# A change to a kernel

A Trainium2 kernel in raw Bass. Each change is traced through the code before it is run; then its result is given, and at the end why.

## The inputs

From the reference program:

~~~python
kernel_name = 'mk_dlrm_tower_d1_rec_r8_c48d35'
~~~

The reference program's inputs, by name, type and shape:

~~~text
dense_ctx: float32 [1024, 16]
ids: int32 [1024, 39]
tbl_0: float32 [125000, 16]
tbl_1: float32 [1250, 16]
tbl_2: float32 [1000, 16]
tbl_3: float32 [1250, 16]
tbl_4: float32 [125000, 16]
tbl_5: float32 [12500, 16]
tbl_6: float32 [1250, 16]
tbl_7: float32 [125000, 16]
tbl_8: float32 [1000, 16]
tbl_9: float32 [1250, 16]
tbl_10: float32 [12500, 16]
tbl_11: float32 [1000, 16]
tbl_12: float32 [125000, 16]
tbl_13: float32 [125000, 16]
tbl_14: float32 [1250, 16]
tbl_15: float32 [12500, 16]
tbl_16: float32 [1000, 16]
tbl_17: float32 [125000, 16]
tbl_18: float32 [1250, 16]
tbl_19: float32 [1000, 16]
tbl_20: float32 [12500, 16]
tbl_21: float32 [125000, 16]
tbl_22: float32 [1250, 16]
tbl_23: float32 [1000, 16]
tbl_24: float32 [125000, 16]
tbl_25: float32 [12500, 16]
tbl_26: float32 [1250, 16]
tbl_27: float32 [1250, 16]
tbl_28: float32 [12500, 16]
tbl_29: float32 [12500, 16]
tbl_30: float32 [12500, 16]
tbl_31: float32 [1250, 16]
tbl_32: float32 [1000, 16]
tbl_33: float32 [125000, 16]
tbl_34: float32 [125000, 16]
tbl_35: float32 [125000, 16]
tbl_36: float32 [1250, 16]
tbl_37: float32 [12500, 16]
tbl_38: float32 [125000, 16]
W_top1: float32 [400, 512]
b_top1: float32 [512]
W_top2: float32 [512, 256]
b_top2: float32 [256]
W_top3: float32 [256, 1]
L0_rec_W0: float32 [128, 1521]
L0_rec_b0: float32 [128]
L0_rec_W1: float32 [128, 4992]
L0_rec_b1: float32 [128]
L0_rec_W2: float32 [128, 4992]
L0_rec_b2: float32 [128]
~~~

## The kernel

This version passes the check below.

~~~python
from contextlib import ExitStack
import concourse.bass as bass
from concourse import mybir
F32 = mybir.dt.float32
F32R = mybir.dt.float32r
I32 = mybir.dt.int32
ALU = mybir.AluOpType
ACT = mybir.ActivationFunctionType
AX = mybir.AxisListType
P = 128
B, F, D, H = 1024, 39, 16, 128
N_CIN = 3
DENSE = 16
TOP1, TOP2 = 512, 256
BLOCK_ROWS = 128
BLOCKS = B // BLOCK_ROWS
BLOCK_COLS = BLOCK_ROWS * D
CHUNKS = 4
CHUNK = BLOCK_COLS // CHUNKS
TILES = BLOCK_COLS // P
TPC = TILES // CHUNKS
TILE_ROWS = P // D
COPIES = 3
PAIRS = COPIES * F
UNITS = -(-(F // 2 + 1) // COPIES)
JB = 4
BANKS = -(-F // JB)
T_RING = 5
Z_RING = 4
A_RING = 4
JOIN_AT = (4, 5)
J1 = F + 1
JPAD = 40
ACT_BANKS = (0, 2, 4, 6, 8)
PAIR_AT = 5
FIELDS_OF = [min(JB, F - JB * q) for q in range(BANKS)]
DVE_BANKS = tuple(q for q in range(BANKS) if q not in ACT_BANKS)
DVE_UNITS = sum(FIELDS_OF[q] for q in DVE_BANKS)
GP_ADDS = {2: 6, 3: 7, 4: 9}
GP_STEPS = len(GP_ADDS) + 1
DVE_LOW = tuple(range(1, UNITS, 2))
DIAG_RING = 2 * TPC
ETR = 4
L2_FROM, L2_SLOTS, L2_EACH = 11, 13, 3
SLOTS = TILES * BANKS
CHUNK_SLOTS = TPC * BANKS
STEP = 3
Z_AT, Z_HI_AT, Z_LO_AT, SUM_AT = 3, 6, 7, 13
X0_TURN_AT, X0_T_AT, X1_HI_AT, X1_LO_AT = 3, 5, 32, 33
TURN_AT = [2 * CHUNK_SLOTS + x for x in (23, 26, 29, 32)]
GATHER_FROM, GATHER_STEP = 3 * CHUNK_SLOTS + 1, 3
GATHERS_FIRST = -(-(SLOTS - GATHER_FROM) // GATHER_STEP)
def dve_units_before(q):
    return sum(FIELDS_OF[x] for x in DVE_BANKS if x < q)
def low_part_count(chunk, t):
    return (UNITS // 2 if t in DVE_LOW else UNITS - UNITS // 2) * chunk + t // 2 + 1
def act_banks_before(q):
    return sum(1 for x in ACT_BANKS if x < q)
def cin_tower(nc, ids, dense_t, w0_fwd, w0_rev, w1, w2, b0, b1_rows, b2, ident, mask,
              w_top1, w_top1_dense, b_top1, w_top2, b_top2, w_top3, out, tables):
    with ExitStack() as ctx:
        def sb(name, shape, dt=F32):
            return ctx.enter_context(nc.sbuf_tensor(name, shape, dt))
        def bank(name):
            return ctx.enter_context(nc.psum_tensor(name, [P, 512], F32))
        def sem(name):
            return ctx.enter_context(nc.semaphore(name))
        w1_hi = sb("w1_hi", [P, F * H], F32R)
        w1_lo = sb("w1_lo", [P, F * H], F32R)
        w2_sb = sb("w2_sb", [P, F, H])
        w0_hi = sb("w0_hi", [PAIRS, UNITS, H], F32R)
        w0_lo = sb("w0_lo", [PAIRS, UNITS, H], F32R)
        ident_sb = sb("ident_sb", [P, P])
        b0_sb = sb("b0_sb", [P, 1])
        b1_sb = sb("b1_sb", [P, H])
        b2_sb = sb("b2_sb", [P, 1])
        b0_d = sb("b0_d", [P, 1])
        b2_d = sb("b2_d", [P, 1])
        wt1_dense = sb("wt1_dense", [DENSE, TOP1])
        wt3 = sb("wt3", [P, TOP2 // P])
        bt1 = sb("bt1", [P, TOP1 // P])
        bt2 = sb("bt2", [P, TOP2 // P])
        ids_cur = sb("ids_cur", [P, F], I32)
        emb = sb("emb", [P, F * D])
        x0 = sb("x0", [2 * F, BLOCK_COLS])
        x0_copies = sb("x0_copies", [PAIRS, 2, CHUNK])
        x0_shifted = sb("x0_shifted", [PAIRS, A_RING, CHUNK])
        x0_t = sb("x0_t", [P, TILES, JPAD])
        z = sb("z", [PAIRS, Z_RING, CHUNK])
        z_hi = sb("z_hi", [PAIRS, Z_RING, CHUNK], F32R)
        z_lo = sb("z_lo", [PAIRS, Z_RING, CHUNK], F32R)
        x1_hi = sb("x1_hi", [P, BLOCK_COLS], F32R)
        x1_lo = sb("x1_lo", [P, BLOCK_COLS], F32R)
        prod = sb("prod", [P, 2, len(ACT_BANKS), JB * H])
        gp_sum = sb("gp_sum", [P, 2, 2, H])
        dve_sum = sb("dve_sum", [P, 2, 2, H])
        x2 = sb("x2", [P, 4, H])
        x0_diag = sb("x0_diag", [P, DIAG_RING, TILE_ROWS, JPAD])
        y_sb = sb("y_sb", [P, JPAD, BLOCK_ROWS])
        feat = sb("feat", [P, N_CIN, B])
        dense = x0_shifted[0:DENSE, 0:B // CHUNK, :].rearrange("p a n -> p (a n)")
        even = prod[:, 0].rearrange("p a n -> p (a n)")
        wt1 = even[:, 0:N_CIN * TOP1].rearrange("p (n m) -> p n m", n=N_CIN)
        wt2 = even[:, N_CIN * TOP1:N_CIN * TOP1 + TOP1 // P * TOP2].rearrange("p (n m) -> p n m", n=TOP1 // P)
        w2_flat = w2_sb[:, :, :].rearrange("p j h -> p (j h)")
        h1 = w2_flat[:, 0:4 * 512].rearrange("p (m n) -> p m n", m=TOP1 // P)
        h2 = w2_flat[:, 4 * 512:6 * 512].rearrange("p (m n) -> p m n", m=TOP2 // P)
        y_out = w2_flat[0:1, 6 * 512:6 * 512 + B]
        w1_raw = y_sb[:, 0:F, :].rearrange("p j h -> p (j h)")
        raw = prod[:, :, :, :].rearrange("p a b c -> p (a b c)")
        n_w0 = UNITS * H
        w0_fwd_raw = raw[0:PAIRS, 0:n_w0]
        w0_rev_raw = raw[0:PAIRS, n_w0:2 * n_w0]
        ps_t = [bank(f"ps_t{i}") for i in range(T_RING)]
        ps_turn = bank("ps_turn")
        ps_x1 = bank("ps_x1")
        ps_y = bank("ps_y")
        consts_in = sem("consts_in")
        mask_in = sem("mask_in")
        w0_in = sem("w0_in")
        w1_in = sem("w1_in")
        w2_in = sem("w2_in")
        top_in = sem("top_in")
        ids_in = sem("ids_in")
        emb_in = sem("emb_in")
        out_done = sem("out_done")
        w0_folded = sem("w0_folded")
        w0_split = sem("w0_split")
        w1_hi_set = sem("w1_hi_set")
        w1_split = sem("w1_split")
        bias_scaled = sem("bias_scaled")
        emb_turned = sem("emb_turned")
        x0_set = sem("x0_set")
        x0_twice = sem("x0_twice")
        copies_in = [sem(f"copies_in{i}") for i in range(2)]
        shifted_in = [sem(f"shifted_in{i}") for i in range(A_RING)]
        x0_turned = sem("x0_turned")
        x0_t_set = sem("x0_t_set")
        z_set = sem("z_set")
        z_hi_set = sem("z_hi_set")
        z_lo_gp = sem("z_lo_gp")
        z_lo_dve = sem("z_lo_dve")
        z_used = sem("z_used")
        x1_hi_set = sem("x1_hi_set")
        x1_done = sem("x1_done")
        bank_done = sem("bank_done")
        dve_steps = sem("dve_steps")
        act_scaled = sem("act_scaled")
        pairs_added = sem("pairs_added")
        gp_steps = sem("gp_steps")
        joined = sem("joined")
        diag_in = [sem(f"diag_in{i}") for i in range(2)]
        y_done = sem("y_done")
        y_set = sem("y_set")
        l2_done = sem("l2_done")
        l1_feat_set = sem("l1_feat_set")
        l2_feat_set = sem("l2_feat_set")
        feat0_done = sem("feat0_done")
        top_mm = sem("top_mm")
        top_act = sem("top_act")
        block = ctx.enter_context(nc.Block())
        def z_lo_set(t):
            return z_lo_dve if t in DVE_LOW else z_lo_gp
        def ring_before(chunk, t):
            return (chunk, t - Z_RING) if t >= Z_RING else (chunk - 1, t - Z_RING + UNITS)
        def position(s, q):
            return s * BANKS + q
        def layer0_at(p):
            c = p // CHUNK_SLOTS + 1
            return c // CHUNKS, c % CHUNKS, p % CHUNK_SLOTS
        @block.sync
        def _(sp):
            sp.dma_start(ids_cur[:, :], ids[0]).then_inc(ids_in, 16)
            sp.dma_start(ident_sb[:, :], ident).then_inc(consts_in, 16)
            for i in range(DIAG_RING):
                sp.dma_start(x0_diag[:, i], mask).then_inc(mask_in, 16)
            sp.dma_start(b0_sb[:, :], b0).then_inc(consts_in, 16)
            sp.dma_start(b1_sb[:, :], b1_rows).then_inc(consts_in, 16)
            sp.dma_start(b2_sb[:, :], b2).then_inc(consts_in, 16)
            sp.dma_start(w0_fwd_raw, w0_fwd).then_inc(w0_in, 16)
            sp.dma_start(w0_rev_raw, w0_rev).then_inc(w0_in, 16)
            sp.dma_start(w1_raw, w1).then_inc(w1_in, 16)
            sp.dma_start(w2_sb[:, :, :], w2).then_inc(w2_in, 16)
            for t, d in ((wt1_dense[:, :], w_top1_dense), (bt1[:, :], b_top1), (bt2[:, :], b_top2),
                         (wt3[:, :], w_top3)):
                sp.dma_start(t, d).then_inc(top_in, 16)
            def next_ids(k):
                sp.wait_ge(emb_in, 16 * F * k)
                src = ids[k] if isinstance(k, int) else ids[bass.ds(k, 1)].rearrange("a p f -> (a p) f")
                sp.dma_start(ids_cur[:, :], src).then_inc(ids_in, 16)
            def diagonal(k, c):
                chunk = CHUNKS * k + c
                sp.wait_ge(x0_t_set, chunk + 1)
                sp.nop(nofuse=True)
                if not (isinstance(chunk, int) and chunk < 2):
                    sp.wait_ge(y_done, TPC * (chunk - 1))
                for r in range(TILE_ROWS):
                    rows = slice(D * r, D * r + D)
                    sp.dma_start(x0_diag[rows, TPC * (c % 2):TPC * (c % 2 + 1), r, 0:F],
                                 x0_t[rows, TPC * c:TPC * (c + 1), 0:F]).then_inc(diag_in[c % 2], 16)
            def shift(k, c, t):
                n = UNITS * (CHUNKS * k + c) + t
                place = (UNITS * c + t) % A_RING
                if not (isinstance(n, int) and n < A_RING):
                    sp.wait_ge(z_set, n - A_RING + 1)
                for g in range(COPIES):
                    by = min(COPIES * t + g, F // 2)
                    sp.dma_start(x0_shifted[F * g:F * (g + 1), place, :],
                                 x0[by:by + F, CHUNK * c:CHUNK * (c + 1)]).then_inc(shifted_in[place], 16)
            def chunk_inputs(k, c):
                chunk = CHUNKS * k + c
                if c == 0:
                    sp.wait_ge(x0_set, ETR * (k + 1))
                    sp.dma_start(x0[F:2 * F, :], x0[0:F, :]).then_inc(x0_twice, 16)
                if not (isinstance(chunk, int) and chunk < 2):
                    sp.wait_ge(x0_turned, chunk - 1)
                    sp.nop(nofuse=True)
                    sp.wait_ge(z_set, UNITS * (chunk - 1))
                for g in range(COPIES):
                    sp.dma_start(x0_copies[F * g:F * (g + 1), c % 2, :],
                                 x0[0:F, CHUNK * c:CHUNK * (c + 1)]).then_inc(copies_in[c % 2], 16)
                if c == 0:
                    sp.wait_ge(x0_twice, 16 * (k + 1))
                    sp.nop(nofuse=True)
                for t in range(A_RING + 1):
                    shift(k, c, t)
                diagonal(k, c)
                for t in range(A_RING + 1, UNITS):
                    shift(k, c, t)
            next_ids(1)
            sp.wait_ge(mask_in, 16 * DIAG_RING)
            for c in range(CHUNKS):
                chunk_inputs(0, c)
            next_ids(2)
            chunk_inputs(1, 0)
            with sp.Fori(1, BLOCKS - 2) as k:
                for c in range(1, CHUNKS):
                    chunk_inputs(k, c)
                next_ids(k + 2)
                chunk_inputs(k + 1, 0)
            for c in range(1, CHUNKS):
                chunk_inputs(BLOCKS - 2, c)
            for c in range(CHUNKS):
                chunk_inputs(BLOCKS - 1, c)
            sp.wait_ge(z_set, UNITS * CHUNKS * BLOCKS)
            sp.dma_start(dense, dense_t).then_inc(top_in, 16)
            sp.wait_ge(gp_steps, GP_STEPS * (TILES * BLOCKS - 1))
            sp.dma_start(wt1, w_top1).then_inc(top_in, 16)
            sp.dma_start(wt2, w_top2).then_inc(top_in, 16)
            sp.wait_ge(top_act, 2 * 7)
            sp.dma_start(out.rearrange("b a -> a b"), y_out[:, :]).then_inc(out_done, 16)
            sp.wait_ge(out_done, 16)
        @block.gpsimd
        def _(gp):
            def gather(f):
                gp.indirect_dma_start(emb[:, D * f:D * f + D], None, tables[f],
                                      bass.IndirectOffsetOnAxis(ap=ids_cur[:, f:f + 1], axis=0)).then_inc(emb_in, 16)
            def layer0(k, c, u):
                t, r = divmod(u - Z_LO_AT, STEP)
                if r == 0 and 0 <= t < UNITS and t not in DVE_LOW:
                    n = (k * CHUNKS + c) * UNITS + t
                    b = (c * UNITS + t) % Z_RING
                    gp.wait_ge(z_hi_set, n + 1)
                    if not (isinstance(n, int) and n < Z_RING):
                        gp.wait_ge(z_used, n - Z_RING + 1)
                    gp.tensor_tensor(z_lo[:, b, :], z[:, b, :], z_hi[:, b, :].bitcast(F32),
                                     ALU.subtract).then_inc(z_lo_gp, 1)
            def block_of(k, first, prepares, gathers):
                for p in range(SLOTS):
                    s, q = divmod(p, BANKS)
                    g = TILES * k + s
                    pair = prod[:, s % 2]
                    for x, n in enumerate(GP_ADDS):
                        if q != GP_ADDS[n]:
                            continue
                        if x == 0:
                            gp.wait_ge(pairs_added, g + 1)
                        else:
                            gp.wait_ge(gp_steps, GP_STEPS * g + x)
                            gp.wait_ge(act_scaled, len(ACT_BANKS) * g + n + 1)
                        gp.tensor_tensor(pair[:, 0, :], pair[:, 0, :], pair[:, n, :], ALU.add).then_inc(gp_steps, 1)
                        if x == len(GP_ADDS) - 1:
                            gp.wait_ge(gp_steps, GP_STEPS * g + x + 1)
                            if s >= 2 or not first:
                                gp.wait_ge(joined, 2 * (g - 1))
                            gp.tensor_tensor(gp_sum[:, s % 2].rearrange("p a h -> p (a h)"), pair[:, 0, 0:2 * H],
                                             pair[:, 0, 2 * H:4 * H], ALU.add).then_inc(gp_steps, 1)
                    ahead, c, u = layer0_at(p)
                    if ahead == 0 or prepares:
                        layer0(k + ahead, c, u)
                    f, r = divmod(p - GATHER_FROM, GATHER_STEP)
                    if gathers and r == 0 and f >= 0:
                        if f == 0:
                            gp.wait_ge(emb_turned, ETR * (k + 2))
                            gp.wait_ge(ids_in, 16 * (k + 3))
                            gp.nop(nofuse=True)
                        gather(f)
                    f, r = divmod(p, GATHER_STEP)
                    if prepares and r == 0 and f + GATHERS_FIRST < F:
                        if f == 0:
                            gp.nop(nofuse=True)
                        gather(f + GATHERS_FIRST)
            gp.wait_ge(ids_in, 16)
            for f in range(F):
                gather(f)
            for u in range(CHUNK_SLOTS):
                layer0(0, 0, u)
            gp.wait_ge(emb_turned, ETR)
            gp.wait_ge(ids_in, 16 * 2)
            for f in range(GATHERS_FIRST):
                gather(f)
            block_of(0, True, True, True)
            with gp.Fori(1, BLOCKS - 2) as k:
                block_of(k, False, True, True)
            block_of(BLOCKS - 2, False, True, False)
            block_of(BLOCKS - 1, False, False, False)
        @block.scalar
        def _(act):
            def turned(k, r):
                if r == 0 and not (isinstance(k, int) and k == 0):
                    act.wait_ge(z_set, UNITS * CHUNKS * k)
                act.wait_ge(emb_turned, ETR * k + r + 1)
                act.activation(
                    x0[0:F, :].rearrange("p (b d) -> p d b", d=D)[:, 4 * r:4 * r + 4, :],
                    ps_turn[0:F, :].rearrange("p (d b) -> p d b", d=4), ACT.Copy).then_inc(x0_set, 1)
            def layer0(k, c, u):
                chunk = CHUNKS * k + c
                cols = slice(c * CHUNK, (c + 1) * CHUNK)
                known = isinstance(chunk, int)
                if u == X0_T_AT:
                    act.wait_ge(x0_turned, chunk + 1)
                    if not (known and chunk < CHUNKS):
                        act.wait_ge(dve_steps, DVE_UNITS * TPC * (chunk - CHUNKS + 1))
                        act.wait_ge(diag_in[c % 2], 16 * TILE_ROWS * (2 * k + c // 2 - 1))
                    act.activation(
                        x0_t[:, TPC * c:TPC * (c + 1), 0:F],
                        ps_turn[:, :].rearrange("p (t j) -> p t j", t=TPC)[:, :, 0:F],
                        ACT.Copy).then_inc(x0_t_set, 1)
                t, r = divmod(u - Z_HI_AT, STEP)
                if r == 0 and 0 <= t < UNITS:
                    n = UNITS * chunk + t
                    b = (c * UNITS + t) % Z_RING
                    act.wait_ge(z_set, n + 1)
                    if not (known and n < Z_RING):
                        act.wait_ge(z_used, n - Z_RING + 1)
                        was, tw = ring_before(chunk, t)
                        act.wait_ge(z_lo_set(tw), low_part_count(was, tw))
                    act.activation(z_hi[:, b, :], z[:, b, :], ACT.Copy).then_inc(z_hi_set, 1)
                if u == X1_HI_AT:
                    act.wait_ge(z_used, UNITS * (chunk + 1))
                    if not (known and chunk < CHUNKS):
                        act.wait_ge(bank_done, BANKS * TPC * (chunk - CHUNKS + 1))
                    act.activation(x1_hi[:, cols], ps_x1[:, :], ACT.Identity,
                                   bias=b0_sb[:, 0:1]).then_inc(x1_hi_set, 1)
            def store_y(k, s):
                act.wait_ge(y_done, TILES * k + s + 1)
                act.activation(y_sb[:, :, TILE_ROWS * s:TILE_ROWS * (s + 1)],
                               ps_y[:, 0:TILE_ROWS * JPAD].rearrange("p (b j) -> p j b", j=JPAD),
                               ACT.Copy).then_inc(y_set, 1)
            def cin_features(k):
                act.wait_ge(l2_done, k + 1)
                act.activation(feat[:, 1, bass.ds(BLOCK_ROWS * k, BLOCK_ROWS)], y_sb[:, F, :],
                               ACT.Copy).then_inc(l1_feat_set, 1)
                act.activation(feat[:, 2, bass.ds(BLOCK_ROWS * k, BLOCK_ROWS)], ps_y[:, 0:BLOCK_ROWS],
                               ACT.Identity, bias=b2_d[:, 0:1]).then_inc(l2_feat_set, 1)
            def block_of(k, first, prepares):
                for p in range(SLOTS):
                    s, q = divmod(p, BANKS)
                    g = TILES * k + s
                    if q in ACT_BANKS:
                        n = ACT_BANKS.index(q)
                        if n == 0 and (s >= 2 or not first):
                            act.wait_ge(gp_steps, GP_STEPS * (g - 1))
                        act.wait_ge(bank_done, BANKS * g + q + 1)
                        for x in range(JB):
                            j = JB * q + x
                            ins = act.activation(prod[:, s % 2, n, H * x:H * (x + 1)],
                                                 ps_t[(BANKS * s + q) % T_RING][:, H * x:H * (x + 1)],
                                                 ACT.Copy, scale=x0_t[:, s, j:j + 1])
                        ins.then_inc(act_scaled, 1)
                    if p == position(0, 9) and not first:
                        store_y(k - 1, TILES - 1)
                    if p == position(2, 4) and not first:
                        cin_features(k - 1)
                    if p == position(2, 8):
                        if not first:
                            act.wait_ge(l1_feat_set, k)
                        store_y(k, 0)
                    if p == position(3, 1):
                        store_y(k, 1)
                    if q == 9 and s >= 3:
                        store_y(k, s - 1)
                    ahead, c, u = layer0_at(p)
                    if ahead == 0 or prepares:
                        layer0(k + ahead, c, u)
                    if prepares and p - 2 in TURN_AT:
                        turned(k + 1, TURN_AT.index(p - 2))
            act.wait_ge(w0_in, 16 * 2)
            act.wait_ge(w0_folded, 1)
            act.activation(w0_hi[:, :, :].rearrange("p t h -> p (t h)"), w0_fwd_raw, ACT.Copy).then_inc(w0_split, 1)
            act.wait_ge(consts_in, 16 * 4)
            act.activation(b0_d[:, :], b0_sb[:, :], ACT.Copy, scale=float(D)).then_inc(bias_scaled, 1)
            act.activation(b2_d[:, :], b2_sb[:, :], ACT.Copy, scale=float(D)).then_inc(bias_scaled, 1)
            act.wait_ge(w1_in, 16)
            act.activation(w1_hi[:, :], w1_raw, ACT.Copy).then_inc(w1_hi_set, 1)
            act.wait_ge(bias_scaled, 2)
            for r in range(ETR):
                turned(0, r)
            for u in range(CHUNK_SLOTS):
                layer0(0, 0, u)
            act.wait_ge(w1_split, 1)
            act.wait_ge(w0_split, 2)
            block_of(0, True, True)
            with act.Fori(1, BLOCKS - 1) as k:
                block_of(k, False, True)
            block_of(BLOCKS - 1, False, False)
            store_y(BLOCKS - 1, TILES - 1)
            cin_features(BLOCKS - 1)
            for half in range(2):
                for m in range(TOP1 // P):
                    act.wait_ge(top_mm, 7 * half + m + 1)
                    if m == 0 and half == 1:
                        act.wait_ge(top_mm, 6)
                    act.activation(h1[:, m, :], ps_t[m][:, :], ACT.Relu, bias=bt1[:, m:m + 1]).then_inc(top_act, 1)
                for m in range(TOP2 // P):
                    act.wait_ge(top_mm, 7 * half + 5 + m)
                    act.activation(h2[:, m, :], (ps_turn, ps_x1)[m][:, :], ACT.Relu,
                                   bias=bt2[:, m:m + 1]).then_inc(top_act, 1)
                act.wait_ge(top_mm, 7 * half + 7)
                act.activation(y_out[:, 512 * half:512 * half + 512], ps_y[0:1, :], ACT.Copy).then_inc(top_act, 1)
        @block.vector
        def _(dve):
            def layer0(k, c, u):
                chunk = CHUNKS * k + c
                cols = slice(c * CHUNK, (c + 1) * CHUNK)
                known = isinstance(chunk, int)
                t, r = divmod(u - Z_AT, STEP)
                if r == 0 and 0 <= t < UNITS:
                    n = UNITS * chunk + t
                    b = (c * UNITS + t) % Z_RING
                    if t == 0:
                        dve.wait_ge(copies_in[c % 2], 16 * COPIES * (2 * k + c // 2 + 1))
                    if not (known and n < Z_RING):
                        was, tw = ring_before(chunk, t)
                        dve.wait_ge(z_lo_set(tw), low_part_count(was, tw))
                    place = (UNITS * c + t) % A_RING
                    fills = UNITS * CHUNKS // A_RING * k + (UNITS * c + t) // A_RING + 1
                    dve.wait_ge(shifted_in[place], 16 * COPIES * fills)
                    dve.tensor_tensor(z[:, b, :], x0_shifted[:, place, :], x0_copies[:, c % 2, :],
                                      ALU.mult).then_inc(z_set, 1)
                t, r = divmod(u - Z_LO_AT, STEP)
                if r == 0 and t in DVE_LOW:
                    n = UNITS * chunk + t
                    b = (c * UNITS + t) % Z_RING
                    dve.wait_ge(z_hi_set, n + 1)
                    if not (known and n < Z_RING):
                        dve.wait_ge(z_used, n - Z_RING + 1)
                    dve.tensor_tensor(z_lo[:, b, :], z[:, b, :], z_hi[:, b, :].bitcast(F32),
                                      ALU.subtract).then_inc(z_lo_dve, 1)
                if u == X1_LO_AT:
                    dve.wait_ge(x1_hi_set, chunk + 1)
                    dve.scalar_tensor_tensor(x1_lo[:, cols], ps_x1[:, :], b0_sb[:, 0:1], x1_hi[:, cols].bitcast(F32),
                                             ALU.add, ALU.subtract).then_inc(x1_done, 1)
                    dve.tensor_reduce(feat[:, 0, bass.ds(BLOCK_ROWS * k + CHUNK // D * c, CHUNK // D)],
                                      ps_x1[:, :].rearrange("p (b d) -> p b d", d=D), AX.X,
                                      ALU.add).then_inc(x1_done, 1)
            def join(k, s, step, early):
                g = TILES * k + s
                mine = dve_sum[:, s % 2].rearrange("p a h -> p (a h)")
                if step == 0:
                    dve.wait_ge(gp_steps, GP_STEPS * (g + 1))
                    dve.wait_ge(dve_steps, DVE_UNITS * (g + 1))
                    dve.tensor_tensor(mine, mine, gp_sum[:, s % 2].rearrange("p a h -> p (a h)"),
                                      ALU.add).then_inc(joined, 1)
                else:
                    dve.wait_ge(joined, 2 * g + 1)
                    if not early:
                        dve.wait_ge(y_done, g - 3)
                    dve.tensor_tensor(x2[:, s % 4, :], dve_sum[:, s % 2, 0, :], dve_sum[:, s % 2, 1, :],
                                      ALU.add).then_inc(joined, 1)
            def block_of(k, first, prepares):
                for p in range(SLOTS):
                    s, q = divmod(p, BANKS)
                    g = TILES * k + s
                    if q in DVE_BANKS:
                        if q == DVE_BANKS[0] and s % TPC == 0:
                            dve.wait_ge(x0_t_set, CHUNKS * k + s // TPC + 1)
                        for x in range(FIELDS_OF[q]):
                            n = dve_units_before(q) + x
                            j = JB * q + x
                            mine = dve_sum[:, s % 2, n % 2, :]
                            t_j = ps_t[(BANKS * s + q) % T_RING][:, H * x:H * (x + 1)]
                            if n >= 2:
                                dve.wait_ge(dve_steps, DVE_UNITS * g + n - 1)
                            elif n == 0 and (s >= 2 or not first):
                                dve.wait_ge(joined, 2 * (g - 1))
                            if x == 0:
                                dve.wait_ge(bank_done, BANKS * g + q + 1)
                            if n == 1:
                                dve.tensor_scalar(mine, t_j, x0_t[:, s, j:j + 1], None, ALU.mult).then_inc(dve_steps, 1)
                            else:
                                dve.scalar_tensor_tensor(mine, t_j, x0_t[:, s, j:j + 1], b1_sb[:, :] if n == 0 else mine,
                                                         ALU.mult, ALU.add).then_inc(dve_steps, 1)
                    if q == PAIR_AT:
                        dve.wait_ge(act_scaled, len(ACT_BANKS) * g + 3)
                        dve.tensor_tensor(prod[:, s % 2, 2, :], prod[:, s % 2, 2, :], prod[:, s % 2, 1, :],
                                          ALU.add).then_inc(pairs_added, 1)
                    if q in JOIN_AT and s > 0:
                        join(k, s - 1, JOIN_AT.index(q), first and s - 1 < 4)
                    if q in JOIN_AT and s == 0 and not first:
                        join(k - 1, TILES - 1, JOIN_AT.index(q), False)
                    ahead, c, u = layer0_at(p)
                    if ahead == 0 or prepares:
                        layer0(k + ahead, c, u)
            dve.wait_ge(w0_in, 16 * 2)
            dve.tensor_tensor(w0_fwd_raw, w0_fwd_raw, w0_rev_raw, ALU.add).then_inc(w0_folded, 1)
            dve.wait_ge(w0_split, 1)
            dve.tensor_tensor(w0_lo[:, :, :].rearrange("p t h -> p (t h)"), w0_fwd_raw,
                              w0_hi[:, :, :].rearrange("p t h -> p (t h)").bitcast(F32),
                              ALU.subtract).then_inc(w0_split, 1)
            dve.wait_ge(w1_hi_set, 1)
            dve.tensor_tensor(w1_lo[:, :], w1_raw, w1_hi[:, :].bitcast(F32), ALU.subtract).then_inc(w1_split, 1)
            dve.wait_ge(consts_in, 16 * 4)
            for u in range(CHUNK_SLOTS):
                layer0(0, 0, u)
            block_of(0, True, True)
            with dve.Fori(1, BLOCKS - 1) as k:
                block_of(k, False, True)
            block_of(BLOCKS - 1, False, False)
            join(BLOCKS - 1, TILES - 1, 0, False)
            join(BLOCKS - 1, TILES - 1, 1, False)
            dve.wait_ge(x1_done, 2 * CHUNKS * BLOCKS)
            dve.wait_ge(bias_scaled, 2)
            dve.tensor_scalar(feat[:, 0, :], feat[:, 0, :], b0_d[:, 0:1], None, ALU.add).then_inc(feat0_done, 1)
        @block.tensor
        def _(pe):
            def turn(k, r):
                if r == 0:
                    if not (isinstance(k, int) and k == 0):
                        pe.wait_ge(x0_t_set, CHUNKS * k)
                    pe.wait_ge(emb_in, 16 * F * (k + 1))
                else:
                    pe.wait_ge(x0_set, ETR * k + r)
                pe.nop(nofuse=True)
                for x in range(4):
                    ins = pe.transpose(ps_turn[0:F, BLOCK_ROWS * x:BLOCK_ROWS * (x + 1)],
                                       emb[:, :].rearrange("p (j d) -> p d j", d=D)[:, 4 * r + x, :],
                                       ident_sb[:, :])
                ins.then_inc(emb_turned, 1)
            def layer0(k, c, u):
                chunk = CHUNKS * k + c
                known = isinstance(chunk, int)
                if u == X0_TURN_AT:
                    if c == 0:
                        pe.wait_ge(x0_set, ETR * (k + 1))
                    else:
                        pe.wait_ge(x0_t_set, chunk)
                    pe.wait_ge(copies_in[c % 2], 16 * COPIES * (2 * k + c // 2 + 1))
                    for t in range(TPC):
                        ins = pe.transpose(ps_turn[:, P * t:P * t + PAIRS], x0_copies[:, c % 2, P * t:P * (t + 1)],
                                           ident_sb[0:PAIRS, 0:PAIRS])
                    ins.then_inc(x0_turned, 1)
                t, r = divmod(u - SUM_AT, STEP)
                if r == 0 and 0 <= t < UNITS:
                    n = UNITS * chunk + t
                    b = (c * UNITS + t) % Z_RING
                    if t == 0 and not (known and chunk == 0):
                        pe.wait_ge(x1_done, 2 * chunk)
                    pe.wait_ge(z_lo_set(t), low_part_count(chunk, t))
                    pe.matmul(ps_x1[:, :], w0_hi[:, t, :], z_hi[:, b, :], start=(t == 0), stop=False)
                    pe.matmul(ps_x1[:, :], w0_lo[:, t, :], z_hi[:, b, :], start=False, stop=False)
                    pe.matmul(ps_x1[:, :], w0_hi[:, t, :], z_lo[:, b, :], start=False,
                              stop=(t == UNITS - 1)).then_inc(z_used, 1)
            def sum_over_d(k, s):
                g = TILES * k + s
                c = s // TPC
                if s % TPC == 0:
                    pe.wait_ge(diag_in[c % 2], 16 * TILE_ROWS * (2 * k + c // 2 + 1))
                if s > 0:
                    pe.wait_ge(y_set, g)
                elif not (isinstance(k, int) and k == 0):
                    pe.wait_ge(l2_feat_set, k)
                pe.wait_ge(joined, 2 * (g + 1))
                pe.matmul(ps_y[:, 0:TILE_ROWS * JPAD], x2[:, s % 4, :],
                          x0_diag[:, s % DIAG_RING].rearrange("p b j -> p (b j)"), start=True, stop=True).then_inc(y_done, 1)
            def layer2(k, j):
                if j == 0:
                    pe.wait_ge(y_set, TILES * (k + 1))
                ins = pe.matmul(ps_y[:, 0:BLOCK_ROWS], w2_sb[:, j, :], y_sb[:, j, :], start=(j == 0), stop=(j == F - 1))
                if j == F - 1:
                    ins.then_inc(l2_done, 1)
            def block_of(k, first, prepares):
                for p in range(SLOTS):
                    s, q = divmod(p, BANKS)
                    g = TILES * k + s
                    if q == 0 and s % TPC == 0:
                        pe.wait_ge(x1_done, 2 * (CHUNKS * k + s // TPC) + 1)
                    if not (first and p < T_RING):
                        so, qo = divmod(p - T_RING, BANKS)
                        go = TILES * k + so
                        if qo in ACT_BANKS:
                            pe.wait_ge(act_scaled, len(ACT_BANKS) * go + act_banks_before(qo) + 1)
                        else:
                            pe.wait_ge(dve_steps, DVE_UNITS * go + dve_units_before(qo + 1))
                    w = FIELDS_OF[q] * H
                    ps = ps_t[p % T_RING][:, 0:w]
                    cols = slice(P * s, P * (s + 1))
                    js = slice(JB * H * q, JB * H * q + w)
                    pe.matmul(ps, x1_hi[:, cols], w1_hi[:, js], start=True, stop=False)
                    pe.matmul(ps, x1_hi[:, cols], w1_lo[:, js], start=False, stop=False)
                    pe.matmul(ps, x1_lo[:, cols], w1_hi[:, js], start=False, stop=True).then_inc(bank_done, 1)
                    if p == position(0, 8) and not first:
                        sum_over_d(k - 1, TILES - 1)
                    if not first and L2_FROM <= p < L2_FROM + L2_SLOTS:
                        for j in range(L2_EACH * (p - L2_FROM), min(F, L2_EACH * (p - L2_FROM + 1))):
                            layer2(k - 1, j)
                    if p == position(2, 7):
                        sum_over_d(k, 0)
                    if p == position(3, 0):
                        sum_over_d(k, 1)
                    if q == 8 and s >= 3:
                        sum_over_d(k, s - 1)
                    ahead, c, u = layer0_at(p)
                    if ahead == 0 or prepares:
                        layer0(k + ahead, c, u)
                    if prepares and p in TURN_AT:
                        turn(k + 1, TURN_AT.index(p))
            pe.wait_ge(consts_in, 16 * 4)
            for r in range(ETR):
                turn(0, r)
            pe.wait_ge(w0_split, 2)
            for u in range(CHUNK_SLOTS):
                layer0(0, 0, u)
            pe.wait_ge(w1_split, 1)
            block_of(0, True, True)
            pe.wait_ge(w2_in, 16)
            with pe.Fori(1, BLOCKS - 1) as k:
                block_of(k, False, True)
            block_of(BLOCKS - 1, False, False)
            sum_over_d(BLOCKS - 1, TILES - 1)
            for j in range(F):
                layer2(BLOCKS - 1, j)
            pe.wait_ge(top_in, 16 * 7)
            pe.wait_ge(feat0_done, 1)
            pe.wait_ge(l2_feat_set, BLOCKS)
            for half in range(2):
                rows = slice(512 * half, 512 * half + 512)
                for m in range(TOP1 // P):
                    if half == 0:
                        pe.wait_ge(dve_steps, DVE_UNITS * TILES * BLOCKS)
                        pe.wait_ge(act_scaled, len(ACT_BANKS) * TILES * BLOCKS)
                    else:
                        pe.wait_ge(top_act, m + 1)
                    for n in range(N_CIN):
                        pe.matmul(ps_t[m][:, :], wt1[:, n, P * m:P * (m + 1)], feat[:, n, rows], start=(n == 0), stop=False)
                    pe.matmul(ps_t[m][:, :], wt1_dense[:, P * m:P * (m + 1)], dense[:, rows], start=False,
                              stop=True).then_inc(top_mm, 1)
                for m in range(TOP2 // P):
                    pe.wait_ge(top_act, 7 * half + TOP1 // P)
                    for n in range(TOP1 // P):
                        ins = pe.matmul((ps_turn, ps_x1)[m][:, :], wt2[:, n, P * m:P * (m + 1)], h1[:, n, :],
                                        start=(n == 0), stop=(n == TOP1 // P - 1))
                    ins.then_inc(top_mm, 1)
                pe.wait_ge(top_act, 7 * half + 6)
                for n in range(TOP2 // P):
                    ins = pe.matmul(ps_y[0:1, :], wt3[:, n:n + 1], h2[:, n, :], start=(n == 0), stop=(n == TOP2 // P - 1))
                ins.then_inc(top_mm, 1)
def _pair_layout(w, reverse):
    import numpy as np
    o = np.zeros((COPIES, F, UNITS, H), w.dtype)
    j = np.arange(F)
    for t in range(UNITS):
        for g in range(COPIES):
            s = COPIES * t + g
            if s > F // 2 or (reverse and s == 0):
                continue
            k = (j + s) % F
            o[g, :, t, :] = (w[:, k, j] if reverse else w[:, j, k]).T
    return o.reshape(PAIRS, UNITS * H)
def kernel(**inputs):
    import numpy as np
    import concourse.bacc as _bacc
    from concourse import mybir as _mybir
    from concourse.bass_utils import run_bass_kernel_spmd as _run
    a = {n: np.asarray(v) for n, v in inputs.items()}
    mask = np.zeros((P, TILE_ROWS, JPAD), np.float32)
    for p in range(P):
        mask[p, p // D, F] = 1.0
    arrays = {
        "ids": a["ids"].reshape(BLOCKS, BLOCK_ROWS, F),
        "dense_t": a["dense_ctx"].T,
        "w0_fwd": _pair_layout(a["L0_rec_W0"].reshape(H, F, F), False),
        "w0_rev": _pair_layout(a["L0_rec_W0"].reshape(H, F, F), True),
        "w1": a["L0_rec_W1"].reshape(H, F, H).transpose(2, 1, 0).reshape(H, F * H),
        "w2": a["L0_rec_W2"].reshape(H, F, H).transpose(2, 1, 0),
        "b0": a["L0_rec_b0"].reshape(H, 1),
        "b1_rows": np.broadcast_to(a["L0_rec_b1"], (P, H)),
        "b2": a["L0_rec_b2"].reshape(H, 1),
        "ident": np.eye(P, dtype=np.float32),
        "mask": mask,
        "w_top1": a["W_top1"][:N_CIN * H].reshape(N_CIN, H, TOP1).transpose(1, 0, 2),
        "w_top1_dense": a["W_top1"][N_CIN * H:],
        "b_top1": a["b_top1"].reshape(TOP1 // P, P).T,
        "w_top2": a["W_top2"].reshape(TOP1 // P, P, TOP2).transpose(1, 0, 2),
        "b_top2": a["b_top2"].reshape(TOP2 // P, P).T,
        "w_top3": a["W_top3"].reshape(TOP2 // P, P).T,
    }
    for f in range(F):
        arrays[f"tbl_{f}"] = a[f"tbl_{f}"]
    nc = _bacc.Bacc("TRN2", target_bir_lowering=False, num_devices=1)
    args, maps = {}, {}
    for n, v in arrays.items():
        v = np.ascontiguousarray(v)
        maps[f"in_{n}"] = v
        args[n] = nc.dram_tensor(f"in_{n}", v.shape, _mybir.dt.from_np(v.dtype), kind="ExternalInput").ap()
    tables = [args.pop(f"tbl_{f}") for f in range(F)]
    out = nc.dram_tensor("out_0", (B, 1), _mybir.dt.float32, kind="ExternalOutput").ap()
    cin_tower(nc, **args, out=out, tables=tables)
    return _run(nc, [maps], core_ids=[0]).results[0]["out_0"]
~~~

## The check

Each version is built for the chip and then run in the instruction-level simulator with its race detector on. The run must end, and the outputs must be finite and agree with the reference within bounds. A version can fail by a data race, a semaphore race, a deadlock, NaN or inf, wrong values, a read of memory that it has not written, or a refusal by the build. The simulator fills memory that was never written with NaN and refuses most reads of bytes that still belong to an earlier tile. The race detector takes semaphore waits and drains, with what follows from them, as order. Queue order serves between TensorE's matmuls and transposes, except in the row-tile case below; on another engine it does not order a compute instruction's write after an earlier compute instruction's read, whatever the distance. It also counts as data races, when nothing orders them, two engines on one PSUM bank and 32-partition quadrant, reads included; two matmuls from different row tiles of one tiling mode into one bank and quadrant; and two Pool instructions in which different Q7 cores both read or both write the same 16 partitions, the cores being counted from each operand's start partition. A wait on an engine's compute instruction covers its earlier compute instructions. Most reads of SBUF or PSUM bytes last written under another tensor's name are refused, padding included.

## Change 1, to the kernel above

~~~diff
--- before.py
+++ after.py
@@ -36,18 +36,18 @@
 FIELDS_OF = [min(JB, F - JB * q) for q in range(BANKS)]
 DVE_BANKS = tuple(q for q in range(BANKS) if q not in ACT_BANKS)
 DVE_UNITS = sum(FIELDS_OF[q] for q in DVE_BANKS)
-GP_ADDS = {2: 6, 3: 7, 4: 9}
+GP_ADDS = {2: 7, 3: 8, 4: 10}
 GP_STEPS = len(GP_ADDS) + 1
 DVE_LOW = tuple(range(1, UNITS, 2))
 DIAG_RING = 2 * TPC
 ETR = 4
-L2_FROM, L2_SLOTS, L2_EACH = 11, 13, 3
+L2_FROM, L2_SLOTS, L2_EACH = 11, 20, 2
 SLOTS = TILES * BANKS
 CHUNK_SLOTS = TPC * BANKS
-STEP = 3
-Z_AT, Z_HI_AT, Z_LO_AT, SUM_AT = 3, 6, 7, 13
-X0_TURN_AT, X0_T_AT, X1_HI_AT, X1_LO_AT = 3, 5, 32, 33
-TURN_AT = [2 * CHUNK_SLOTS + x for x in (23, 26, 29, 32)]
+STEP = 4
+Z_AT, Z_HI_AT, Z_LO_AT, SUM_AT = 0, 3, 4, 10
+X0_TURN_AT, X0_T_AT, X1_HI_AT, X1_LO_AT = 3, 5, 35, 36
+TURN_AT = [2 * CHUNK_SLOTS + x for x in (20, 23, 26, 29)]
 GATHER_FROM, GATHER_STEP = 3 * CHUNK_SLOTS + 1, 3
 GATHERS_FIRST = -(-(SLOTS - GATHER_FROM) // GATHER_STEP)
 def dve_units_before(q):
@@ -318,7 +318,9 @@
         def _(act):
             def turned(k, r):
                 if r == 0 and not (isinstance(k, int) and k == 0):
-                    act.wait_ge(z_set, UNITS * CHUNKS * k)
+                    act.wait_ge(copies_in[1], 16 * COPIES * (CHUNKS // 2) * k)
+                    for place in range(A_RING):
+                        act.wait_ge(shifted_in[place], 16 * COPIES * (UNITS * CHUNKS // A_RING) * k)
                 act.wait_ge(emb_turned, ETR * k + r + 1)
                 act.activation(
                     x0[0:F, :].rearrange("p (b d) -> p d b", d=D)[:, 4 * r:4 * r + 4, :],
@@ -380,13 +382,13 @@
                         ins.then_inc(act_scaled, 1)
                     if p == position(0, 9) and not first:
                         store_y(k - 1, TILES - 1)
-                    if p == position(2, 4) and not first:
+                    if p == position(3, 2) and not first:
                         cin_features(k - 1)
-                    if p == position(2, 8):
+                    if p == position(3, 5):
                         if not first:
                             act.wait_ge(l1_feat_set, k)
                         store_y(k, 0)
-                    if p == position(3, 1):
+                    if p == position(3, 7):
                         store_y(k, 1)
                     if q == 9 and s >= 3:
                         store_y(k, s - 1)
@@ -614,9 +616,9 @@
                     if not first and L2_FROM <= p < L2_FROM + L2_SLOTS:
                         for j in range(L2_EACH * (p - L2_FROM), min(F, L2_EACH * (p - L2_FROM + 1))):
                             layer2(k - 1, j)
-                    if p == position(2, 7):
+                    if p == position(3, 3):
                         sum_over_d(k, 0)
-                    if p == position(3, 0):
+                    if p == position(3, 6):
                         sum_over_d(k, 1)
                     if q == 8 and s >= 3:
                         sum_over_d(k, s - 1)
~~~

### Trace

1. Hunks in order.
   - `GP_ADDS` moves its slots from 6, 7, 9 to 7, 8, 10. It touches `prod`, `gp_sum`, `pairs_added`, `act_scaled` and `gp_steps`.
   - `L2_SLOTS, L2_EACH` become 20 and 2: layer-2 matmuls into `ps_y`.
   - `STEP` becomes 4, with new `Z_AT`, `Z_HI_AT`, `Z_LO_AT`, `SUM_AT`, `X1_HI_AT`, `X1_LO_AT`: the `z`, `z_hi`, `z_lo` rings, `ps_x1` and their semaphores.
   - `TURN_AT` offsets drop by 3: `ps_turn`, `x0`, `emb_turned`.
   - `turned` swaps its `z_set` wait for `copies_in[1]` and four `shifted_in` waits.
   - `cin_features`, `store_y(k, 0)` and `store_y(k, 1)` move to positions (3,2), (3,5) and (3,7).
   - `sum_over_d(k, 0)` and `sum_over_d(k, 1)` move to (3,3) and (3,6).

2. Constants: `BLOCKS` = 8, `TILES` = 16, `TPC` = 4, `BANKS` = ceil(39/4) = 10, `UNITS` = ceil(20/3) = 7, `SLOTS` = 160 and `CHUNK_SLOTS` = 40. `GP_STEPS` = 3+1 = 4 and `DVE_UNITS` = 19.

3. `GP_ADDS` in the Pool loop: `s, q = divmod(p, BANKS)`, so q runs 0..9. For each tile, `if q != GP_ADDS[n]: continue` is tested for n = 2, 3, 4. With n=2 the slot is 7, which exists; with n=3 it is 8, which exists; with n=4 it is 10. Can q ever equal 10? The divisor is `BANKS` = 10, so the remainder never reaches 10, and there is no clamp or carry into the next tile. The body for x == 2 is therefore never emitted. That body holds the add of `pair[:, 4, :]` and, under `if x == len(GP_ADDS) - 1`, the only write to `gp_sum` in this loop, with two `gp_steps` increments. Each tile emits two increments at most, while `GP_STEPS` still counts four.

4. First trip, tile g = 0. Pool at q=7 waits `pairs_added` >= 1; VectorE supplies it at q=5 after `act_scaled` >= 3. The add gives `gp_steps` = 1. At q=8, Pool waits `gp_steps` >= 1 and `act_scaled` >= 0+3+1 = 4; ScalarE gives the fourth at q=6. `gp_steps` becomes 2. Nothing else in tile 0 raises it.

5. VectorE reaches slot (1,4). `JOIN_AT` = (4, 5), so `join(0, 0, 0, ...)` runs and issues `dve.wait_ge(gp_steps, GP_STEPS * (g + 1))`, a wait for 4. Could tile 1 lift the count to 4? Pool in tile 1 needs `pairs_added` >= 2 at q=7. VectorE raises that at (1,5), behind its own blocked wait. Pool stops, with the count at 2. Even were VectorE let past, Pool at (1,8) would wait `gp_steps` >= 4*1+1 = 5 with only 3 reached. The gap cannot close.

6. The other engines follow. ScalarE at tile 2 waits `gp_steps` >= 4*(2-1) = 4. PE at slot p needs VectorE's bank at p-5: bank (1,5) is consumed by the VectorE work at q=5, so PE stops at slot (2,0). The main loop never proceeds beyond the start of block 0, and SP later blocks on `z_set` counts. The stop is independent of timing.

7. Does anything fail before it? The preliminary `layer0(0, 0, u)` and slots 0..14 with the new spacing need a check. Z falls at u = 0, 4, ..., 24; z_hi at 3, ..., 27; z_lo at 4, ..., 28; sums at 10, ..., 34; X1 at 35 and 36, all below 40, so all seven units are emitted. z for t=4 at u=16 waits for z_lo of t=0, emitted at u=4. z_hi for t=4 at u=19 waits `z_used` >= 1, from the sum at u=10. The WAR on `z` stays closed by `dve.wait_ge(z_lo_set(tw), low_part_count(was, tw))`, since that z_lo itself waited on `z_hi_set`. PE waits for z_lo before reading `z_hi` and `z_lo`, so that order is value-based and does not depend on slots.

8. SP during that phase: `diagonal` sits between shift 4 and shift 5 and waits `x0_t_set`, which ScalarE raises at u=5 after the PE transpose at u=3. z for t=5 at u=20 comes after both, so no cycle arises here. The copy buffer is still guarded by the `x0_turned` and `z_set` waits in `chunk_inputs`.

9. The new `turned` wait, for k=1: `copies_in[1]` >= 16*3*2 = 96, exactly two chunk fills (c = 1, 3). `shifted_in[place]` >= 48*7 = 336, with 28 units over 4 places being 7 fills each. The shift of unit 27 waits only `z_set` >= 24, so it is reachable. `copies_in[0]` is covered through z work that ScalarE has already waited on. The full counts also cover the reads of `x0` by every shift, so this relaxation looks sound, and it lies at p = 102, past the stop.

10. Layer 2: 20*2 = 40 covers all 39 fields, at slots 11..30. `l2_done` then precedes `cin_features` at 32 and `sum_over_d(k, 0)` at 33, which waits `l2_feat_set`. `store_y(k, 0)` at 35 feeds the wait at 36, the store at 37 feeds tile 2 at 38, and tile 2's join is at (3,5). The x2 ring needs tile 0 consumed by (5,5), which holds. None of these adds a cycle.

11. Could the missing `gp_sum` be read unwritten instead? The only reader in `join` is behind the wait for 4, so it never runs. Shapes and operands are unchanged, and nothing printed makes the build refuse an omitted Python branch.

12. Weighing: the one certain fault is the slot number 10 in a loop over 0..9. It drops two of four promised `gp_steps` increments per tile. VectorE should stop at slot (1,4) of the first block with `gp_steps` at 2 against 4, and every other engine should pile up behind it. No race is found ahead of that point. The forecast is a deadlock.

Verdict before the run: it deadlocks (chance of passing: 1 in 100).

### Result

The version deadlocked.

~~~text
DeadlockException: Deadlock detected!
simulate(): machine quiescent with 41 timeline(s) still parked — deadlock:
  core 0 I-1119: parked on SemWait { wait: SyncWait { sync_type: semaphore, id: 135, ant_name: Some("pairs_added"), wait_mode: sem_ge_imm, wait_value: Some(2), wait_reg: None }, receive_overhead_ns: 35 }
  core 0 I-169: parked on SemWait { wait: SyncWait { sync_type: semaphore, id: 125, ant_name: Some("z_set"), wait_mode: sem_ge_imm, wait_value: Some(12), wait_reg: None }, receive_overhead_ns: 0 }
  core 0 I-2269: parked on SemWait { wait: SyncWait { sync_type: semaphore, id: 125, ant_name: Some("z_set"), wait_mode: sem_ge_imm, wait_value: Some(12), wait_reg: None }, receive_overhead_ns: 4 }
  core 0 I-4618: parked on SemWait { wait: SyncWait { sync_type: semaphore, id: 136, ant_name: Some("gp_steps"), wait_mode: sem_ge_imm, wait_value: Some(4), wait_reg: None }, receive_overhead_ns: 11 }
  core 0 I-8686: parked on SemWait { wait: SyncWait { sync_type: semaphore, id: 133, ant_name: Some("dve_steps"), wait_mode: sem_ge_imm, wait_value: Some(31), wait_reg: None }, receive_overhead_ns: 29 }
[cut]
~~~

## Why change 1 failed

Another version passed the same check. Against the failing version:

~~~diff
--- before.py
+++ after.py
@@ -36,7 +36,7 @@
 FIELDS_OF = [min(JB, F - JB * q) for q in range(BANKS)]
 DVE_BANKS = tuple(q for q in range(BANKS) if q not in ACT_BANKS)
 DVE_UNITS = sum(FIELDS_OF[q] for q in DVE_BANKS)
-GP_ADDS = {2: 7, 3: 8, 4: 10}
+GP_ADDS = {2: 6, 3: 8, 4: 9}
 GP_STEPS = len(GP_ADDS) + 1
 DVE_LOW = tuple(range(1, UNITS, 2))
 DIAG_RING = 2 * TPC
~~~

The Pool loop takes its slot from `s, q = divmod(p, BANKS)` with `BANKS` = 10, so q runs 0 to 9. Under `GP_ADDS = {2: 7, 3: 8, 4: 10}` the test `if q != GP_ADDS[n]: continue` skips n = 4 in every tile. That branch holds the add of `pair[:, 4, :]` and the write of `gp_sum`, hence two of the four increments counted by `GP_STEPS = len(GP_ADDS) + 1`.

Tile 0 leaves `gp_steps` at 2. VectorE parks at slot (1,4) in `join`, wanting 4, and Pool parks at (1,7) on `pairs_added` >= 2, which VectorE would raise at (1,5). Both values are in the message. The rest follows: `z_set` stands at 7 + 4 = 11, so SP and ScalarE want 12, and PE wants `dve_steps` >= 19 + 12 = 31 before slot (2,0).

In the repair `4: 9` is what cures it: the last add and the `gp_sum` write are emitted again. Moving entry 2 from 7 to 6 is not needed for that by the code; that variant was not run.

The rule comes from the code, a wait above the increments that can ever arrive. A chip would hang too (not run): the code has no other source of `gp_steps`, and the hang page lists unsatisfiable semaphore waits as a cause.

The trace in hindsight. The forecast was right. Step 3 decided it: q never equals 10, so two increments per tile vanish; steps 4 and 5 give the waits for 4 and for `pairs_added` >= 2 that the message prints.

Step 6 is false where it says "ScalarE at tile 2 waits `gp_steps` >= 4*(2-1) = 4". ScalarE never gets there. In slot (1,9), p = 19, `z_hi` for n = 11 waits `z_set` >= 12, with 11 reached. Its PE stop at slot (2,0) fits the printed 31.

The deadlock itself says nothing about the relaxed waits of step 9 or the layer-2 moves of step 10, which lie past the stop. The passing version keeps both, which settles them for the simulator.

To carry over. When a table of slot numbers is shifted and matched by equality inside a loop, check every entry against the loop's range, then count the increments that a missed entry removes from the waits built on its length.
